# A change to a kernel

A Trainium2 kernel in raw Bass. Each change is traced through the code before it is run; then its result is given, and at the end why.

## The inputs

The reference program's inputs, by name, type and shape:

~~~text
x: float32 [128, 32, 512]
cond_128: float32 [128, 128]
fside_S_0: float32 [32]
L0_cond_W0: float32 [128, 128]
L0_cond_b0: float32 [128]
L0_cond_W1: float32 [128, 128]
L0_cond_b1: float32 [128]
L0_cond_W2: float32 [128, 8]
L0_cond_b2: float32 [8]
L0_cond_weight: float32 [8, 32, 32, 1]
L0_cond_bias_k: float32 [8, 32]
L0_attn_Wq: float32 [512, 512]
L0_attn_Wk: float32 [512, 128]
L0_attn_Wv: float32 [512, 128]
L0_attn_Wo: float32 [512, 512]
L0_cond2_weight: float32 [32, 8, 9]
L0_cond2_c_weight: float32 [32, 128]
L0_ffn_base_W: float32 [512, 512]
L0_ffn_base_b: float32 [512]
L0_ffn_router_W: float32 [15, 512]
L0_ffn_router_b: float32 [15]
L0_ffn_A: float32 [8, 16, 512]
L0_ffn_B: float32 [8, 512, 16]
L0_ffn_expert_map: int32 [15]
~~~

## The kernel

This version passes the check below. Parts that the changes do not touch are left out, as marked.

~~~python
from contextlib import ExitStack
import numpy as np
import concourse.bass as bass
from concourse import mybir
F32 = mybir.dt.float32
F32R = mybir.dt.float32r
BF16 = mybir.dt.bfloat16
I32 = mybir.dt.int32
ALU = mybir.AluOpType
ACT = mybir.ActivationFunctionType
AX = mybir.AxisListType
P = 128
B = 128
S = 32
D = 512
NB = P // S
G = B // NB
HD = 16
HALF = HD // 2
NKV = 8
NQ = 4
HK = NKV // 2
KC = D // P
PH = 4
TAPS = 9
PAD = 4
SHIFTS = 3
CG = 8
NE = 8
RANK = 16
NR = 2 * NE - 1
NAR = 144
# ... lines 33 to 36 left out
C_ID = 0
# ... lines 38 to 41 left out
C_SIN = C_COS + HD
C_E = C_SIN + HD
C_N = C_E + NE
def constants():
# ... lines 46 to 50 left out
    for b in range(NB):
        c[r, C_KV + HK * b + (r // HD + 2 * (b % 2)) % HK] = 1
    c[r, C_SEQ + r // S] = 1
    inv = (np.float32(1) / np.float32(10000.0) ** (np.arange(0, HD, 2, dtype=np.float32) / np.float32(HD))).astype(np.float32)
# ... lines 55 to 57 left out
    c[:, C_E:C_N] = np.arange(NE)
# ... lines 59 to 61 left out
def peeled(t, n):
    return isinstance(t, int) and t == n
def wait(eng, sem, count):
    if not isinstance(count, int) or count > 0:
        eng.wait_ge(sem, count)
def build(nc, x, cond, fside, cW0, cb0, cW1, cb1, cW2, cb2, cweight, cbias, Wq, Wk, Wv, Wo,
          convw, convc, baseW, baseb, routerW, routerb, loraA, loraB, emap, const, out):
    with ExitStack() as ctx:
        def sb(name, shape, dt=F32):
            return ctx.enter_context(nc.sbuf_tensor(name, shape, dt))
        def sem(name):
            return ctx.enter_context(nc.semaphore(name))
        cst = sb("cst", [P, C_N])
        ident = cst[:, C_ID:C_ID + P]
# ... lines 76 to 81 left out
        wo_hi = sb("wo_hi", [P, NQ, D], F32R)
        wo_lo = sb("wo_lo", [P, NQ, D], F32R)
        ffn_hi = sb("ffn_hi", [P, PH, D + NAR], F32R)
        ffn_lo = sb("ffn_lo", [P, PH, D + NAR], F32R)
        base_hi, ar_hi = ffn_hi[:, :, 0:D], ffn_hi[:, :, D:D + NAR]
        base_lo, ar_lo = ffn_lo[:, :, 0:D], ffn_lo[:, :, D:D + NAR]
# ... lines 88 to 90 left out
        mixb = sb("mixb", [P, B * S])
        scratch = sb("scratch", [P, B * S])
        convW = sb("convW", [SHIFTS * S, S // CG, PH, CG])
        biasT = sb("biasT", [P, B])
        basebB = sb("basebB", [P, D])
        routerbB = sb("routerbB", [P, NR])
        emapB = sb("emapB", [P, NR], I32)
        emapF = sb("emapF", [P, NR])
        expert = sb("expert", [P, NE, NR])
        raw = sb("raw", [P, 4096 + 3 * D])
# ... lines 101 to 108 stand in the diff
        raw2 = sb("raw2", [P, 4 * D])
        rawo = raw2[:, :].rearrange("p (g n) -> p g n", g=NQ)
        x1c = raw2[:, D:2 * D].rearrange("p (j n) -> p j n", j=PH)
        x1b = raw2[:, 2 * D:3 * D].rearrange("p (j n) -> p j n", j=PH)
        outS = raw2[:, 3 * D:4 * D]
        raw3 = sb("raw3", [P, 4 * D])
        rawbase = raw3[:, :].rearrange("p (j n) -> p j n", j=PH)
# ... lines 116 to 150 left out
        cvR = sb("cvR", [S, PH, SHIFTS, CG, PH])
        warm = sb("warm", [P, 1])
        zero = sb("zero", [P, 1])
# ... lines 154 to 160 left out
        qT = qk_t[:, 0:D].rearrange("p (b g q) -> p b g q", b=NB, g=NQ)
        kT = qk_t[:, D:2 * D].rearrange("p (b k m) -> p b k m", b=NB, k=HK)
        vS = sb("vS", [P, P])
        vB = sb("vB", [P, NB, 2, 2 * HD])
        mx = sb("mx", [P, NB * NKV])
        sm = sb("sm", [P, NB * NKV])
        rz = sb("rz", [P, NB * NKV])
        oT_hi = sb("oT_hi", [P, NQ, NB, S], F32R)
        oT_lo = sb("oT_lo", [P, NQ, NB, S], F32R)
        x1p = sb("x1p", [P, PH, P + 2])
        x1 = x1p[:, :, 1:P + 1]
# ... lines 172 to 174 left out
        arS = sb("arS", [P, NAR])
        lg = sb("lg", [P, NR])
        ex = sb("ex", [P, NR])
# ... lines 178 to 181 left out
        rest = sb("rest", [P, NR])
        sel = sb("sel", [P, NR])
        selE = sb("selE", [P, NE, NR])
        we = sb("we", [P, NE])
        hw = sb("hw", [P, NE, RANK])
        hwT_hi = sb("hwT_hi", [P, P], F32R)
        hwT_lo = sb("hwT_lo", [P, P], F32R)
        mixb_dram = nc.dram_tensor("mixb_dram", [B, S], F32, kind="Internal").ap()
        v_dram = nc.dram_tensor("v_dram", [P, P], F32, kind="Internal").ap()
        x1_dram = nc.dram_tensor("x1_dram", [NB * PH, CG * PH, P + 2], F32, kind="Internal").ap()
        mixw_dram = nc.dram_tensor("mixw_dram", [B, S, S], F32, kind="Internal").ap()
        bank = [ctx.enter_context(nc.psum_tensor(f"bank{i}", [P, 512], F32)) for i in range(0)]
        ps = ctx.enter_context(nc.psum_tensor("ps", [P, 8, 512], F32))
        names = ("const cond cc fside cW0 cW1 cW2 cb0 cb1 cb2 cbias cw cwL wq0 wq1 wq2 wq3 wkv wo base A B R convw basebB "
                 "routerbB emap").split()
        ld = {n: sem("ld_" + n) for n in names}
        cT_ps, cT_sb, cc_ps, cc_sb = sem("cT_ps"), sem("cT_sb"), sem("cc_ps"), sem("cc_sb")
        mixb_in2, wq_lo_pool, pads_sb, q_ps = sem("mixb_in2"), sem("wq_lo_pool"), sem("pads_sb"), sem("q_ps")
        h1_ps, h1_sb, h2_ps, h2_sb = sem("h1_ps"), sem("h1_sb"), sem("h2_ps"), sem("h2_sb")
        lg_ps, aM, aE, aZ, att_sb = sem("lg_ps"), sem("aM"), sem("aE"), sem("aZ"), sem("att_sb")
        attT_ps, attT_sb = sem("attT_ps"), sem("attT_sb")
        aggb_ps, aggb_sb = sem("aggb_ps"), sem("aggb_sb")
        aggb_dram, mixb_in = sem("aggb_dram"), sem("mixb_in")
        cwI_sb, cvR_sb, cv_ps = sem("cwI_sb"), sem("cvR_sb"), sem("cv_ps")
        warm_sb, aggw_ps, aggw_act, aggw_dve = sem("warm_sb"), sem("aggw_ps"), sem("aggw_act"), sem("aggw_dve")
        mixw_zero, mixw_out1, mixw_out, mixw0_sb = sem("mixw_zero"), sem("mixw_out1"), sem("mixw_out"), sem("mixw0_sb")
        mixw_in2, mixw_in = sem("mixw_in2"), sem("mixw_in")
        cwB_sb, cwR_ps, attE0, weighed_sb, mix0_sb = sem("cwB_sb"), sem("cwR_ps"), sem("attE0"), sem("weighed_sb"), sem("mix0_sb")
        biasR_sb, ones_sb, mixb0_ps, mixb0_sb = sem("biasR_sb"), sem("ones_sb"), sem("mixb0_ps"), sem("mixb0_sb")
        baseT_ps, arT_ps, loraT_ps = sem("baseT_ps"), sem("arT_ps"), sem("loraT_ps")
# ... lines 212 to 218 stand in the diff
        qkv_ps, rope_t, qk_sb = sem("qkv_ps"), sem("rope_t"), sem("qk_sb")
        vS_sb, v_out, vB_in = sem("vS_sb"), sem("v_out"), sem("vB_in")
        qT_ps, kT_ps, qT_sb, kT_sb = sem("qT_ps"), sem("kT_ps"), sem("qT_sb"), sem("kT_sb")
        s_ps, mx_sb, sx_sb, p_sb = sem("s_ps"), sem("mx_sb"), sem("sx_sb"), sem("p_sb")
        sm_sb, rz_sb, pn0_sb, pn_sb = sem("sm_sb"), sem("rz_sb"), sem("pn0_sb"), sem("pn_sb")
        pT_ps, pT_sb, o_ps = sem("pT_ps"), sem("pT_sb"), sem("o_ps")
        oT_hi_sb, oT_hi_dve, oT_lo_sb = sem("oT_hi_sb"), sem("oT_hi_dve"), sem("oT_lo_sb")
        wo_ps, x1_sb, x1b_sb, x1c_sb = sem("wo_ps"), sem("x1_sb"), sem("x1b_sb"), sem("x1c_sb")
        z_ps, zs_sb, z_hi_sb, z_lo_sb = sem("z_ps"), sem("zs_sb"), sem("z_hi_sb"), sem("z_lo_sb")
        convW_sb, fsideR_sb = sem("convW_sb"), sem("fsideR_sb")
        ar_ps, ar_sb, lg_sb, top_sb = sem("ar_ps"), sem("ar_sb"), sem("lg_sb"), sem("top_sb")
        ex_sb, top2_sb, rest_sb, sel_sb, selE_sb = sem("ex_sb"), sem("top2_sb"), sem("rest_sb"), sem("sel_sb"), sem("selE_sb")
        we_sb, hw_sb, hwT_ps, hwT_hi_sb, hwT_lo_sb = sem("we_sb"), sem("hw_sb"), sem("hwT_ps"), sem("hwT_hi_sb"), sem("hwT_lo_sb")
        ffn_ps, last_ps, last_sb, out_sb = sem("ffn_ps"), sem("last_ps"), sem("last_sb"), sem("out_sb")
# ... lines 233 to 236 left out
        def load_mixw(eng, lo, hi, done):
            for b in range(NB):
                eng.dma_start(mixw[S * b:S * (b + 1), lo:hi, b, :],
                              mixw_dram.rearrange("(g b) i o -> b i g o", b=NB)[b, :, lo:hi, :]).then_inc(done, 16)
        def iterate(eng, steps):
            for t in range(-1, 4):
                steps(t)
            with eng.Fori(4, G - 1) as t:
                steps(t)
# ... lines 246 to 252 stand in the diff
            return w[:, :, :, :].rearrange("p g (b a) q -> p a g b q", a=2)[:, a, :, :, :]
        def value_bank(a, t):
            if peeled(t, G - 1):
                return (4, 0)[a]
            return (4, 7)[a]
        def heads_ps(a, t):
            return ps[:, value_bank(a, t), 0:2 * P].rearrange("p (b g q) -> p g b q", b=NB // 2, g=NQ)
        block = ctx.enter_context(nc.Block())
        @block.sync
        def _(sp):
# ... lines 263 to 268 left out
            sp.dma_start(ccS[:, :], convc).then_inc(ld["cc"], 16)
            sp.dma_start(fsideS[:, :], fside.rearrange("(a o) -> a o", a=1)).then_inc(ld["fside"], 16)
            sp.wait_ge(ld["cW1"], 16)
            sp.wait_ge(ld["cb1"], 16)
            sp.dma_start(xm[:, :], group(x_g, 0)).then_inc(xm_in, 16)
            for c in range(KC):
# ... lines 275 to 296 stand in the diff
            def load_values(u):
                sp.wait_ge(v_out, 16 * (u + 1))
                for k in range(HK):
                    at = HD * (k % 2)
                    sp.dma_start(vB[S * k:S * (k + 1), :, :, at:at + HD].rearrange("m b h d -> m (b h) d"),
                                 v_dram.rearrange("(m b) (h k d) -> k m (b h) d", b=NB, h=2, d=HD)[k]).then_inc(vB_in, 16)
            sp.wait_ge(pads_sb, 1)
            store_values(0)
            load_values(0)
# ... lines 306 to 317 stand in the diff
            def load_bias(u):
                sp.dma_start(mixb[:, bass.ds(u * P, P)],
                             mixb_dram.rearrange("(g b) s -> g (b s)", b=NB)[bass.ds(u, 1), :].rearrange("a n -> (a n)")
                             .partition_broadcast(P)).then_inc(mixb_in2, 16)
            def steps(t):
                if live(t + 2) and not peeled(t, 0):
                    sp.wait_ge(y_ps, t + 2)
                    sp.dma_start(xm[:, :], group(x_g, t + 2)).then_inc(xm_in, 16)
                if peeled(t, G - 1):
                    load_values(t)
                if live(t - 1):
                    sp.wait_ge(x1_out, 16 * t)
                    for s in range(SHIFTS):
                        sp.dma_start(xc[S * s:S * (s + 1), :, :],
# ... lines 332 to 337 stand in the diff
                    store_output(t)
                if live(t + 1):
                    store_values(t + 1)
                if live(t):
                    sp.wait_ge(x1_sb, t + 1)
                    sp.dma_start(x1_dram.rearrange("q (i j) n -> (q i) j n", j=PH), x1p[:, :, :]).then_inc(x1_out, 16)
# ... lines 344 to 355 left out
        def _(pe):
# ... lines 357 to 367 left out
            nc.tensor.transpose(ps[:, 0, 0:P], condS[:, :], ident).then_inc(cT_ps, 1)
# ... lines 369 to 375 left out
            for h in range(2):
                last = mm(ps[:, 6, h * P:(h + 1) * P], cwB[:, h, :, :].rearrange("p b i -> p (b i)"), ident,
# ... lines 378 to 386 left out
            nc.tensor.transpose(ps[0:2 * S, 0, 0:P], attP[:, :, :].rearrange("p h k -> p (h k)"), ident).then_inc(attT_ps, 1)
# ... lines 388 to 397 left out
                    rows = slice(S * h, S * h + NCOND)
                    mm(ps[:, 6 + h, :], attT[rows, :], cwI[rows, :, :].rearrange("k i o -> k (i o)"),
                       start=True, stop=True).then_inc(aggw_ps, 1)
            def keep_warm(products):
                for _ in range(products):
                    mm(ps[:, 0, :], wo_hi[:, 0, 0:P], wo_hi[:, 1, :], start=True, stop=True)
# ... lines 404 to 411 stand in the diff
                                                   ident)
                    last.then_inc(baseT_ps, 1)
            def prepare_ar():
                pe.wait_ge(ld["A"], 16)
                pe.wait_ge(ld["R"], 16)
                pe.wait_ge(aggw_act, 1)
                pe.wait_ge(aggw_dve, 1)
                for j in range(PH):
                    at = ps[:, 6 + j // 2, :].rearrange("p (c n) -> p c n", c=2)[:, j % 2, :]
                    nc.tensor.transpose(at[:, 0:P], rawA.rearrange("o (p j) -> o j p", j=PH)[:, j, :], ident)
                    last = nc.tensor.transpose(at[:, P:P + NR],
                                               rawR[0:NR, :].rearrange("o (p j) -> o j p", j=PH)[:, j, :],
                                               cst[0:NR, C_ID:C_ID + NR])
                    if j % 2:
                        last.then_inc(arT_ps, 1)
            def prepare_conv():
                pe.wait_ge(cvR_sb, 1)
                for j in range(PH):
                    nc.tensor.transpose(ps[0:SHIFTS * S, 3, j * S:(j + 1) * S],
                                        cvR[:, j, :, :, :].rearrange("o s i a -> o (s i a)"),
                                        cst[0:S, C_ID:C_ID + S])
                pe.wait_ge(fsideR_sb, 1)
                pe.wait_ge(ones_sb, 1)
                mm(ps[:, 3, P:P + B], ccT[:, :, :, :].rearrange("p g j o -> p (g j o)"), condT[:, :], start=True, stop=False)
# ... lines 436 to 445 stand in the diff
                wait(pe, out_sb, u - 3)
                for c in range(KC):
                    last = mm(ps[:, 2, c * P:(c + 1) * P], xm[:, c * P:(c + 1) * P],
                              mixw[:, bass.ds(u, 1), :, :].rearrange("p a b o -> p (a b o)"),
                              start=True, stop=True)
                last.then_inc(y_ps, 1)
# ... lines 452 to 492 left out
            def project(u):
                pe.wait_ge(oT_hi_sb, u + 1)
                pe.wait_ge(oT_hi_dve, u + 1)
                wait(pe, x1_sb, u)
                for n, (a, b) in enumerate(((oT_hi, wo_hi), (oT_hi, wo_lo), (oT_lo, wo_hi))):
                    if n == 2:
                        pe.wait_ge(oT_lo_sb, u + 1)
                    for g in range(NQ):
                        last = mm(ps[:, 3, :], a[:, g, :, :].rearrange("p b q -> p (b q)"), b[:, g, :],
                                  start=(n == 0 and g == 0), stop=(n == 2 and g == NQ - 1))
                last.then_inc(wo_ps, 1)
            def transpose_qk(t):
# ... lines 505 to 507 left out
                nc.tensor.transpose(ps[:, 5, 0:P], qk[:, D:D + P], ident).then_inc(kT_ps, 1)
                for g in range(NQ):
                    last = nc.tensor.transpose(ps[:, 4, g * P:(g + 1) * P], qk[:, g * P:(g + 1) * P], ident)
                last.then_inc(qT_ps, 1)
            def feed_forward(u):
# ... lines 513 to 516 left out
                for n, (a, b) in enumerate(terms):
                    last = mm(ps[:, 7, 0:D - BASE6 + NAR], a, b[:, BASE6:D + NAR], start=(n == 0), stop=(n == len(terms) - 1))
# ... lines 519 to 524 left out
            def last_feed_forward():
# ... lines 526 to 528 left out
                for n, (a, b) in enumerate(high):
                    mm(ps[:, 7, 0:NAR], a, b[:, D:D + NAR], start=(n == 0), stop=False)
                pe.wait_ge(z_lo_sb, G)
                for n, (a, b) in enumerate(low):
                    last = mm(ps[:, 7, 0:NAR], a, b[:, D:D + NAR], start=False, stop=(n == PH - 1))
# ... lines 534 to 559 left out
            def transpose_z(u):
                pe.wait_ge(zs_sb, u + 1)
                for b in range(NB):
                    last = nc.tensor.transpose(ps[:, 3 if peeled(u, G - 1) else 7, b * P:(b + 1) * P], zs[:, b * P:(b + 1) * P], ident)
                last.then_inc(zT_ps, 1)
            def transpose_p(t):
# ... lines 566 to 569 left out
                for b in range(NB):
                    for h in range(2):
                        at = 2 * (b % 2) + h
                        last = nc.tensor.transpose(ps[:, 2 + 2 * (b // 2), at * P:(at + 1) * P],
                                                   pr[:, (NB * h + b) * P:(NB * h + b + 1) * P], ident)
                    if b % 2:
                        last.then_inc(pT_ps, 1)
            def values(t):
# ... lines 578 to 585 stand in the diff
                for b in range(NB):
                    for h in range(2):
                        for r in range(2):
                            rows = slice(2 * S * r, 2 * S * (r + 1))
                            to = S * (2 * h + (r + b) % 2)
                            last = mm(ps[to:to + S, value_bank(b % 2, t), b // 2 * P:(b // 2 + 1) * P],
                                      vB[rows, b, h, :], prT[rows, 2 * b + h, :], start=True, stop=True)
                last.then_inc(o_ps, 1)
            def transpose_hw(u):
# ... lines 595 to 606 stand in the diff
                    transpose_z(t - 2)
                if peeled(t, G + 1):
                    lora(t - 3)
                if peeled(t, -1):
                    pe.wait_ge(mixw0_sb, 1)
                if peeled(t, 3):
                    pe.wait_ge(mixw_in, 16 * NB)
                if peeled(t, 0):
                    pe.wait_ge(mixw_in2, 16 * NB)
                if live(t + 1):
                    mix(t + 1)
                if peeled(t, -1):
                    first_bias()
                    mixing_weights()
                if peeled(t, 2):
# ... lines 622 to 629 stand in the diff
                    last_feed_forward()
                if live(t + 1):
                    queries(t + 1)
                    keys_values(t + 1)
                if peeled(t, -1):
                    prepare_conv()
                if peeled(t, 0):
                    pe.wait_ge(convW_sb, 1)
                if peeled(t, G - 1):
                    pe.wait_ge(sx_sb, 2 * G)
# ... lines 640 to 648 stand in the diff
                    keep_warm(4)
                    conv(t - 1)
                if live(t - 2):
                    transpose_hw(t - 2)
                if peeled(t, G + 1):
                    keep_warm(2)
                    last_lora()
                if live(t - 1) and not peeled(t, G):
# ... lines 657 to 662 stand in the diff
                    pe.wait_ge(wo_hi_sb, NQ)
                    pe.wait_ge(wo_lo_sb, NQ)
                if live(t):
                    project(t)
                if peeled(t, G - 1):
                    lora(t - 2)
            iterate(pe, steps)
        @block.scalar
        def _(act):
# ... lines 672 to 694 left out
            for c in range(KC):
                act.wait_ge(ld[f"wq{c}"], 16)
                copy(wqkv_hi[:, c, 0:D].rearrange("p (g k d) -> p g k d", g=NQ, k=NKV),
                     rawq[:, c, :].rearrange("p (k g d) -> p g k d", k=NKV, g=NQ)).then_inc(wqkv_hi_sb, 1)
            def prepare_kv():
                act.wait_ge(ld["wkv"], 32)
                copy(wqkv_hi[:, :, D:D + 2 * P], rawkv).then_inc(wqkv_hi_sb, 1)
# ... lines 702 to 707 stand in the diff
                act.wait_ge(mixw_zero, 1)
                act.wait_ge(mixw_out1, 16)
                load_mixw(act, 1, 4, mixw_in2)
            def prepare_wo(heads):
                act.wait_ge(ld["wo"], 16 * NKV)
                for g in heads:
                    copy(wo_hi[:, g, :].rearrange("p (j n) -> p j n", j=PH),
                         rawo[:, g, :].rearrange("p (n j) -> p j n", j=PH)).then_inc(wo_hi_sb, 1)
            def prepare_base(phases):
                for j in phases:
                    act.wait_ge(baseT_ps, j + 1)
                    copy(base_hi[:, j, :], ps[:, base_bank(j), :]).then_inc(base_hi_sb, 1)
# ... lines 720 to 722 left out
            def prepare_ar():
                for h in range(2):
                    act.wait_ge(arT_ps, h + 1)
                    act.wait_ge(pads_sb, 1)
                    copy(ar_hi[:, 2 * h:2 * h + 2, 0:P + NR],
                         ps[:, 6 + h, :].rearrange("p (c n) -> p c n", c=2)[:, :, 0:P + NR]).then_inc(ar_hi_sb, 1)
            def exponentials(t, h):
                act.wait_ge(sx_sb, 2 * t + 1 + h)
                nc.scalar.activation(pr[:, D * h:D * (h + 1)], sx[:, D * h:D * (h + 1)], ACT.Exp, scale=HD ** -0.5).then_inc(p_sb, 1)
            def keep_values():
                for b in range(NB):
                    rows = slice(S * b, S * (b + 1))
                    if b % 2 == 0:
                        copy(vS[rows, :], ps[rows, 1, P:2 * P])
                        continue
                    pairs, pairs_ps = (w.rearrange("p (h r d) -> p r h d", h=2, r=2) for w in (vS[rows, :], ps[rows, 1, P:2 * P]))
                    for r in range(2):
                        last = copy(pairs[:, r, :, :], pairs_ps[:, 1 - r, :, :])
                last.then_inc(vS_sb, 1)
            def transposed_p(t, h):
                act.wait_ge(pT_ps, 2 * t + 1 + h)
                copy(prT[:, 4 * h:4 * h + 4, :].rearrange("p k n -> p (k n)"), ps[:, 2 + 2 * h, :]).then_inc(pT_sb, 1)
            def high_hwT(t):
                act.wait_ge(hwT_ps, t - 1)
                copy(hwT_hi[:, :], ps[:, 7, 0:P]).then_inc(hwT_hi_sb, 1)
            def next_y_hi(u):
# ... lines 749 to 771 stand in the diff
                    exponentials(t, 0)
                if live(t - 2):
                    act.wait_ge(ar_ps, t - 1)
                    at = 0 if peeled(t, G + 1) else D - BASE6
                    copy(arS[:, :], ps[:, 7, at:at + NAR]).then_inc(ar_sb, 1)
                if live(t):
                    exponentials(t, 1)
                if live(t - 2):
# ... lines 780 to 788 stand in the diff
                    transposed_p(t, 1)
                if live(t - 2) and not peeled(t, G - 1):
                    high_hwT(t)
                if live(t) and not peeled(t, G - 1):
                    transposed_p(t, 1)
                if live(t):
                    act.wait_ge(o_ps, t + 1)
# ... lines 796 to 803 stand in the diff
            iterate(act, steps)
# ... lines 805 to 812 stand in the diff
                                      ).then_inc(cwI_sb, 1)
            pool.wait_ge(cwI_sb, 2)
            nc.gpsimd.memset(ones8, 1.0).then_inc(ones_sb, 1)
# ... lines 816 to 827 stand in the diff
                nc.gpsimd.tensor_tensor(wqkv_lo[:, c, 0:D].rearrange("p (g k d) -> p g k d", g=NQ, k=NKV),
                                        rawq[:, c, :].rearrange("p (k g d) -> p g k d", k=NKV, g=NQ),
                                        wqkv_hi[:, c, 0:D].rearrange("p (g k d) -> p g k d", g=NQ, k=NKV).bitcast(F32),
                                        ALU.subtract).then_inc(wq_lo_pool, 1)
            pool.wait_ge(ld["wkv"], 32)
            pool.wait_ge(wqkv_hi_sb, KC + 1)
            nc.gpsimd.tensor_tensor(wqkv_lo[:, :, D:D + 2 * P], rawkv, wqkv_hi[:, :, D:D + 2 * P].bitcast(F32),
                                    ALU.subtract).then_inc(wq_lo_pool, 1)
            def prepare_wo(heads):
                for g in heads:
                    pool.wait_ge(wo_hi_sb, g + 1)
                    nc.gpsimd.tensor_tensor(wo_lo[:, g, :].rearrange("p (j n) -> p j n", j=PH),
                                            rawo[:, g, :].rearrange("p (n j) -> p j n", j=PH),
                                            wo_hi[:, g, :].rearrange("p (j n) -> p j n", j=PH).bitcast(F32),
                                            ALU.subtract).then_inc(wo_lo_sb, 1)
            def first_half(t):
                p3 = pr[:, 0:D].rearrange("p (h m) -> p h m", m=S)
                pool.wait_ge(rz_sb, 2 * t + 1)
                nc.gpsimd.tensor_tensor(p3, p3, rz[:, 0:16].unsqueeze(2).broadcast_to([P, 16, S]), ALU.mult).then_inc(pn0_sb, 1)
            def steps(t):
                if live(t + 1) and not peeled(t, -1):
# ... lines 849 to 855 stand in the diff
                if peeled(t, 0):
                    prepare_wo((2, 3))
                if live(t + 1) and not peeled(t, -1):
                    pool.wait_ge(rope_t, 2 * (t + 2))
                    nc.gpsimd.tensor_tensor(qk[:, :], t1, t2[:, :], ALU.add).then_inc(qk_sb, 1)
                if live(t - 1):
                    wait(pool, out_sb, t - 1)
                    pool.wait_ge(x1c_sb, t)
                    if peeled(t, 1):
                        pool.wait_ge(pads_sb, 1)
                    nc.gpsimd.tensor_tensor(x1b, x1c, zero[:, :].unsqueeze(2).broadcast_to([P, PH, P]), ALU.add).then_inc(x1b_sb, 1)
                if live(t):
                    pool.wait_ge(x1_sb, t + 1)
# ... lines 869 to 874 left out
        def _(dve):
# ... lines 876 to 882 left out
            for h in range(2):
                v.memset(query16[h * P // 2 + S:(h + 1) * P // 2, :], 0.0)
                rows = slice(h * P // 2, h * P // 2 + S)
                v.tensor_copy(query16[rows, :].rearrange("p (g q) -> p g q", q=S),
                              cst[rows, C_ID + h * P // 2:C_ID + h * P // 2 + S].unsqueeze(1).broadcast_to([S, NQ, S]))
# ... lines 888 to 927 left out
            def prepare_q(c):
                dve.wait_ge(ld[f"wq{c}"], 16)
                dve.wait_ge(wqkv_hi_sb, c + 1)
                minus(wqkv_lo[:, c, 0:D].rearrange("p (g k d) -> p g k d", g=NQ, k=NKV),
                      rawq[:, c, :].rearrange("p (k g d) -> p g k d", k=NKV, g=NQ),
                      wqkv_hi[:, c, 0:D].rearrange("p (g k d) -> p g k d", g=NQ, k=NKV)).then_inc(wqkv_lo_sb, 1)
            def first_y_lo():
                dve.wait_ge(y_hi_sb, 1)
                minus(y_lo[:, :], ys[:, :], y_hi[:, :]).then_inc(y_lo_sb, 1)
            def keep_mixing_weights():
                dve.wait_ge(aggw_ps, 2)
                v.tensor_copy(aggS[:, S // 2:S, :].rearrange("p i o -> p (i o)"), ps[:, 7, :]).then_inc(aggw_dve, 1)
            def order_taps():
                dve.wait_ge(ld["convw"], 16)
                dve.wait_ge(cvZ_sb, 1)
                taps = cvS[:, :].rearrange("o (i k) -> o i k", i=CG)
                for j in range(PH):
                    for s in range(SHIFTS):
                        at = PH * s - j
                        lo, hi = max(0, -at), min(PH, TAPS - at)
                        last = v.tensor_copy(cvR[:, j, s, :, lo:hi], taps[:, :, at + lo:at + hi])
# ... lines 949 to 952 left out
            def prepare_conv():
                dve.wait_ge(cv_ps, 1)
                v.tensor_copy(biasT[:, :], ps[:, 3, P:P + B])
                v.tensor_copy(convW[:, :, :, :], ps[0:SHIFTS * S, 3, 0:PH * S].rearrange("p (j g o) -> p g j o", j=PH, o=CG)
                              ).then_inc(convW_sb, 1)
            def prepare_base(phases):
# ... lines 959 to 964 stand in the diff
                dve.wait_ge(emapF_sb, 1)
                v.tensor_tensor(selE[:, :, :], emapF[:, :].unsqueeze(1).broadcast_to([P, NE, NR]),
                                cst[:, C_E:C_E + NE].unsqueeze(2).broadcast_to([P, NE, NR]), ALU.is_equal).then_inc(emapF_sb, 1)
                dve.wait_ge(emapF_sb, 2)
                v.tensor_scalar(expert[:, :, :], selE[:, :, :], LORA_SCALE, None, ALU.mult).then_inc(emapF_sb, 1)
            def prepare_lora():
                dve.wait_ge(lora_hi_sb, 1)
                minus(lora_lo[:, :], ps[:, 6, :], lora_hi[:, :]).then_inc(lora_lo_sb, 1)
            def prepare_ar():
                for h in range(2):
                    dve.wait_ge(ar_hi_sb, h + 1)
                    last = minus(ar_lo[:, 2 * h:2 * h + 2, 0:P + NR],
                                 ps[:, 6 + h, :].rearrange("p (c n) -> p c n", c=2)[:, :, 0:P + NR],
                                 ar_hi[:, 2 * h:2 * h + 2, 0:P + NR])
                last.then_inc(prep_sb, 1)
                dve.wait_ge(ld["routerbB"], 16)
            def route(u):
                dve.wait_ge(ar_sb, u + 1)
                v.tensor_tensor(lg[:, :], arS[:, P:P + NR], routerbB[:, :], ALU.add).then_inc(lg_sb, 1)
                dve.wait_ge(lg_sb, u + 1)
                v.tensor_reduce(top[:, :], lg[:, :], AX.X, ALU.max, negate=True).then_inc(top_sb, 1)
            def route2(u):
# ... lines 987 to 998 left out
                v.tensor_tensor(selE[:, :, :], sel[:, :].unsqueeze(1).broadcast_to([P, NE, NR]), expert[:, :, :],
# ... lines 1000 to 1003 left out
                v.scalar_tensor_tensor(hw[:, :, :], arS[:, 0:P].rearrange("p (e r) -> p e r", e=NE), exR[:, :],
                                       we[:, :].unsqueeze(2).broadcast_to([P, NE, RANK]), ALU.mult, ALU.mult
                                       ).then_inc(hw_sb, 1)
            def rope(t, n, ready, at, width):
                dve.wait_ge(ready, t + 1)
                wait(dve, qk_sb, t)
                h = width // HD
                src, a, b = (w.rearrange("p (h d) -> p h d", d=HD) for w in
                             (ps[:, n, 0:width], t1[:, at:at + width], t2[:, at:at + width]))
                v.tensor_tensor(a, src, cst[:, C_COS:C_SIN].unsqueeze(1).broadcast_to([P, h, HD]), ALU.mult)
# ... lines 1014 to 1017 left out
                last.then_inc(rope_t, 1)
# ... lines 1019 to 1073 left out
            def steps(t):
                if live(t):
                    keys(t)
                if live(t - 1):
# ... lines 1078 to 1081 left out
                    v.tensor_tensor(x1, ps[:, 3, :].rearrange("p (j n) -> p j n", j=PH),
                                    xr[:, :].rearrange("p (n j) -> p j n", j=PH), ALU.add).then_inc(x1_sb, 1)
                if live(t - 2):
                    dve.wait_ge(z_hi_sb, t - 1)
                    minus(z_lo[:, :, :].rearrange("p j (q o) -> p j q o", o=CG), z_transposed(t - 2),
                          z_hi[:, :, :].rearrange("p j (q o) -> p j q o", o=CG)).then_inc(z_lo_sb, 1)
                if peeled(t, G) or peeled(t, G + 1):
# ... lines 1089 to 1106 stand in the diff
                if peeled(t, 2):
                    prepare_lora()
# ... lines 1109 to 1119 stand in the diff
                    rope(t + 1, 1, qkv_ps, D, P)
                    dve.wait_ge(rope_t, 2)
                    v.tensor_tensor(qk[:, :], t1, t2[:, :], ALU.add).then_inc(qk_sb, 1)
                    prepare_conv()
                if live(t - 2) and not (peeled(t, G - 1) or peeled(t, G)):
                    low_hwT(t)
                if live(t + 1) and not peeled(t, -1):
# ... lines 1127 to 1138 stand in the diff
_INS = ["x", "cond_128", "fside_S_0", "L0_cond_W0", "L0_cond_b0", "L0_cond_W1", "L0_cond_b1", "L0_cond_W2",
        "L0_cond_b2", "L0_cond_weight", "L0_cond_bias_k", "L0_attn_Wq", "L0_attn_Wk", "L0_attn_Wv", "L0_attn_Wo",
        "L0_cond2_weight", "L0_cond2_c_weight", "L0_ffn_base_W", "L0_ffn_base_b", "L0_ffn_router_W",
        "L0_ffn_router_b", "L0_ffn_A", "L0_ffn_B", "L0_ffn_expert_map"]
def kernel(**inputs):
    import concourse.bacc as bacc
    from concourse.bass_utils import run_bass_kernel_spmd
# ... lines 1146 to 1152 left out
    out = nc.dram_tensor("out", (B, S, D), F32, kind="ExternalOutput").ap()
# ... lines 1154 to 1156 left out
~~~

## The check

Each version is built for the chip and then run in the instruction-level simulator with its race detector on. The run must end, and the outputs must be finite and agree with the reference within bounds. A version can fail by a data race, a semaphore race, a deadlock, NaN or inf, wrong values, a read of memory that it has not written, or a refusal by the build. The simulator fills memory that was never written with NaN and refuses most reads of bytes that still belong to an earlier tile.

## Change 1, to the kernel above

~~~diff
--- before.py
+++ after.py
@@ -101,8 +101,9 @@
         rawq = raw[:, 0:2048].rearrange("p (c n) -> p c n", c=KC)
         rawkv = raw[:, 2048:3072].rearrange("p (c n) -> p c n", c=KC)
         rawA = raw[:, 3072:3584]
-        rawB = raw[:, 3584:4096].rearrange("p (j e r) -> p j e r", e=NE, j=PH)
+        rawB = raw[:, 3584:4096].rearrange("p (e j r) -> p e j r", e=NE, j=PH)
         rawR = raw[:, 4096:4608]
+        phB = raw[:, 4608:5120].rearrange("p (j e r) -> p j e r", e=NE, j=PH)
         sx = raw[:, 0:1024]
         pr = raw[:, 1024:2048]
         prT = raw[:, 2048:3072].rearrange("p (k n) -> p k n", k=NKV)
@@ -212,7 +213,7 @@
         base_hi_sb, base_lo_sb = sem("base_hi_sb"), sem("base_lo_sb")
         ar_hi_sb, ar_lo_sb, lora_hi_sb, lora_lo_sb = sem("ar_hi_sb"), sem("ar_lo_sb"), sem("lora_hi_sb"), sem("lora_lo_sb")
         wqkv_hi_sb, wqkv_lo_sb, wo_hi_sb, wo_lo_sb = sem("wqkv_hi_sb"), sem("wqkv_lo_sb"), sem("wo_hi_sb"), sem("wo_lo_sb")
-        emapF_sb, prep_sb = sem("emapF_sb"), sem("prep_sb")
+        emapF_sb, prep_sb, phB_sb = sem("emapF_sb"), sem("prep_sb"), sem("phB_sb")
         xm_in, xr_in, out_st = sem("xm_in"), sem("xr_in"), sem("out_st")
         x1_out, xc_in, zT_ps, x1pad_sb, cvZ_sb = sem("x1_out"), sem("xc_in"), sem("zT_ps"), sem("x1pad_sb"), sem("cvZ_sb")
         y_ps, ys_sb, y_hi_sb, y_lo_sb = sem("y_ps"), sem("ys_sb"), sem("y_hi_sb"), sem("y_lo_sb")
@@ -246,7 +247,7 @@
             for t in range(G - 1, G + 2):
                 steps(t)
         def base_bank(j):
-            return (6, 5, 6, 7)[j]
+            return (6, 7, 3, 2)[j]
         def z_transposed(u):
             return ps[:, 3 if peeled(u, G - 1) else 7, :].rearrange("p (q j o) -> p j q o", j=PH, o=CG)
         def heads(w, a):
@@ -275,22 +276,18 @@
                 sp.dma_start(rawq[:, c, :], Wq[c * P:(c + 1) * P, :]).then_inc(ld[f"wq{c}"], 16)
             sp.dma_start(rawkv[:, :, 0:P], Wk.rearrange("(c p) n -> p c n", p=P)).then_inc(ld["wkv"], 16)
             sp.dma_start(rawkv[:, :, P:2 * P], Wv.rearrange("(c p) n -> p c n", p=P)).then_inc(ld["wkv"], 16)
+            for k in range(NKV):
+                sp.dma_start(rawo[HD * k:HD * (k + 1), :, :],
+                             Wo.rearrange("(k g d) n -> k d g n", k=NKV, g=NQ)[k]).then_inc(ld["wo"], 16)
             sp.dma_start(rawA, loraA.rearrange("e r l -> (e r) l")).then_inc(ld["A"], 16)
             sp.dma_start(rawR[0:NR, :], routerW).then_inc(ld["R"], 16)
-            for j in range(PH):
-                sp.dma_start(rawB[:, j, :, :], loraB.rearrange("e (p j) r -> j p e r", j=PH)[j]).then_inc(ld["B"], 16)
             sp.wait_ge(y_ps, 1)
             sp.dma_start(xm[:, :], group(x_g, 1)).then_inc(xm_in, 16)
             sp.wait_ge(aggb_sb, 1)
             sp.dma_start(mixb_dram, aggb[:, :]).then_inc(aggb_dram, 16)
-            for k in range(NKV):
-                sp.dma_start(rawo[HD * k:HD * (k + 1), :, :],
-                             Wo.rearrange("(k g d) n -> k d g n", k=NKV, g=NQ)[k]).then_inc(ld["wo"], 16)
             mixb_row = mixb_dram.rearrange("b s -> (b s)")
             sp.wait_ge(aggb_dram, 16)
             sp.dma_start(mixb[:, P:4 * P], mixb_row[P:4 * P].partition_broadcast(P)).then_inc(mixb_in, 16)
-            sp.wait_ge(mixw_in2, 16 * NB)
-            sp.dma_start(rawbase, baseW.rearrange("(p j) l -> p j l", j=PH)).then_inc(ld["base"], 16)
             def store_values(u):
                 sp.wait_ge(vS_sb, u + 1)
                 sp.dma_start(v_dram.rearrange("(m b) c -> b m c", b=NB), vS[:, :]).then_inc(v_out, 16)
@@ -306,12 +303,11 @@
             sp.dma_start(xr[:, :], group(x_g, 0)).then_inc(xr_in, 16)
             sp.wait_ge(y_ps, 2)
             sp.dma_start(xm[:, :], group(x_g, 2)).then_inc(xm_in, 16)
+            sp.dma_start(rawbase, baseW.rearrange("(p j) l -> p j l", j=PH)).then_inc(ld["base"], 16)
             sp.wait_ge(mixw_zero, 1)
             sp.wait_ge(aggw_act, 1)
             sp.wait_ge(aggw_dve, 1)
             sp.dma_start(mixw_dram[4 * NB:B, :, :], aggS[4 * NB:B, :, :]).then_inc(mixw_out, 16)
-            sp.wait_ge(mixw_out, 16)
-            load_mixw(sp, 4, G, mixw_in)
             def store_output(t):
                 sp.wait_ge(out_sb, t - 1)
                 sp.dma_start(group(out_g, t - 2), outS).then_inc(out_st, 16)
@@ -332,6 +328,11 @@
                                      x1_dram[:, :, s:s + P].rearrange("q r n -> r q n")).then_inc(xc_in, 16)
                 if live(t) and not peeled(t, 0) and not peeled(t, G - 1):
                     load_values(t)
+                if peeled(t, 1):
+                    sp.dma_start(rawB.rearrange("p e j r -> p e (j r)"), loraB.rearrange("e (p j) r -> p e (j r)", j=PH)
+                                 ).then_inc(ld["B"], 16)
+                    sp.wait_ge(mixw_out, 16)
+                    load_mixw(sp, 4, G, mixw_in)
                 if peeled(t, G):
                     store_output(t - 1)
                 if live(t - 2) and not peeled(t, G - 1):
@@ -404,8 +405,8 @@
             def prepare_base(phases):
                 pe.wait_ge(ld["base"], 16)
                 for j in phases:
-                    if j >= 2:
-                        pe.wait_ge(base_lo_sb, j - 1)
+                    if j == 2:
+                        pe.wait_ge(x1_sb, 1)
                     for jo in range(PH):
                         last = nc.tensor.transpose(ps[:, base_bank(j), jo * P:(jo + 1) * P],
                                                    rawbase[:, jo, :].rearrange("o (p j) -> o j p", j=PH)[:, j, :],
@@ -436,10 +437,10 @@
                 mm(ps[:, 3, P:P + B], fsideR[:, :, :, :].rearrange("p g j o -> p (g j o)"), ones8[0:1, :], start=False, stop=True
                    ).then_inc(cv_ps, 1)
             def prepare_lora():
-                pe.wait_ge(ld["B"], 16 * PH)
+                pe.wait_ge(phB_sb, 1)
                 for j in range(PH):
                     last = nc.tensor.transpose(ps[:, 6, j * P:(j + 1) * P],
-                                               rawB[:, j, :, :].rearrange("p e r -> p (e r)"), ident)
+                                               phB[:, j, :, :].rearrange("p e r -> p (e r)"), ident)
                 last.then_inc(loraT_ps, 1)
             def mix(u):
                 pe.wait_ge(xm_in, 16 * (u + 1))
@@ -578,8 +579,10 @@
                 pe.wait_ge(vB_in, 16 * HK * (t + 1))
                 if live(t - 2) and not peeled(t, G - 1):
                     pe.wait_ge(hwT_lo_sb, t - 1)
+                if peeled(t, 0):
+                    pe.wait_ge(prep_sb, 1)
                 if peeled(t, 1):
-                    pe.wait_ge(base_lo_sb, PH)
+                    pe.wait_ge(base_lo_sb, 3)
                 pe.wait_ge(pT_sb, 2 * t + 2)
                 if not isinstance(t, int):
                     mm(ps[0:S, 4, 0:2], convW[:, 0, :, :].rearrange("p j o -> p (j o)"), xc[:, 0, 0:2], start=True, stop=True)
@@ -595,12 +598,8 @@
                 pe.wait_ge(hw_sb, u + 1)
                 nc.tensor.transpose(ps[:, 7, 0:P], hw[:, :, :].rearrange("p e r -> p (e r)"), ident).then_inc(hwT_ps, 1)
             def steps(t):
-                if peeled(t, 1):
-                    pe.wait_ge(base_lo_sb, 2)
                 if live(t):
                     transpose_qk(t)
-                if peeled(t, 0):
-                    prepare_ar()
                 if peeled(t, 2):
                     pe.wait_ge(base_lo_sb, PH)
                 if live(t - 2):
@@ -622,8 +621,10 @@
                     prepare_lora()
                 if live(t):
                     scores(t)
+                if peeled(t, 0):
+                    prepare_ar()
                 if peeled(t, 1):
-                    prepare_base((2, 3))
+                    prepare_base((0, 1, 2))
                 if live(t - 2) and not peeled(t, G + 1):
                     feed_forward(t - 2)
                 if peeled(t, G + 1):
@@ -640,9 +641,6 @@
                     keep_warm(6)
                 if live(t):
                     transpose_p(t)
-                if peeled(t, 0):
-                    pe.wait_ge(prep_sb, 1)
-                    prepare_base((0, 1))
                 if peeled(t, G - 1):
                     values(t)
                 if peeled(t, G):
@@ -657,6 +655,8 @@
                     conv(t - 1)
                 if live(t) and not peeled(t, G - 1):
                     values(t)
+                if peeled(t, 1):
+                    prepare_base((3,))
                 if live(t - 2) and not (isinstance(t, int) and t >= G - 1):
                     lora(t - 2)
                 if peeled(t, 0):
@@ -702,6 +702,7 @@
             def keep_mixing_weights():
                 act.wait_ge(aggw_ps, 1)
                 copy(aggS[:, 0:S // 2, :].rearrange("p i o -> p (i o)"), ps[:, 6, :]).then_inc(aggw_act, 1)
+            def pass_mixing_weights():
                 act.wait_ge(aggw_act, 1)
                 act.wait_ge(aggw_dve, 1)
                 act.dma_start(mixw_dram[NB:4 * NB, :, :], aggS[NB:4 * NB, :, :]).then_inc(mixw_out1, 16)
@@ -749,23 +750,24 @@
                 act.wait_ge(ys_sb, u + 1)
                 copy(y_hi[:, :], ys[:, :]).then_inc(y_hi_sb, 1)
             def steps(t):
+                if peeled(t, 0):
+                    act.wait_ge(rope_t, 2)
+                    keep_values()
                 if live(t):
                     act.wait_ge(qT_ps, t + 1)
                     copy(qT, ps[:, 4, :].rearrange("p (g b q) -> p b g q", g=NQ, b=NB)).then_inc(qT_sb, 1)
                 if live(t - 2):
                     act.wait_ge(zT_ps, t - 1)
                     copy(z_hi[:, :, :].rearrange("p j (q o) -> p j q o", o=CG), z_transposed(t - 2)).then_inc(z_hi_sb, 1)
-                if peeled(t, 0):
-                    act.wait_ge(rope_t, 2)
-                    keep_values()
-                    prepare_ar()
                 if live(t + 1):
                     next_y_hi(t + 1)
                 if peeled(t, 0):
+                    prepare_wo((2, 3))
+                if peeled(t, -1):
+                    keep_mixing_weights()
+                    prepare_kv()
+                    pass_mixing_weights()
                     prepare_wo((0, 1))
-                if peeled(t, -1):
-                    prepare_kv()
-                    keep_mixing_weights()
                 if peeled(t, 2):
                     prepare_lora()
                 if live(t):
@@ -780,9 +782,9 @@
                     act.wait_ge(top_sb, t - 1)
                     nc.scalar.activation(ex[:, :], lg[:, :], ACT.Exp, bias=top[:, :], accum_out=exZ[:, :]).then_inc(ex_sb, 1)
                 if peeled(t, 0):
-                    prepare_wo((2, 3))
+                    prepare_ar()
                 if peeled(t, 1):
-                    prepare_base((2, 3))
+                    prepare_base((0, 1, 2))
                 if live(t):
                     transposed_p(t, 0)
                 if live(t) and peeled(t, G - 1):
@@ -796,8 +798,8 @@
                     copy(heads(oT_hi, 0), heads_ps(0, t)).then_inc(oT_hi_sb, 1)
                 if peeled(t, G - 1):
                     high_hwT(t)
-                if peeled(t, 0):
-                    prepare_base((0, 1))
+                if peeled(t, 1):
+                    prepare_base((3,))
                 if live(t + 1) and not peeled(t, -1):
                     act.wait_ge(rope_t, 2 * (t + 2))
                     keep_values()
@@ -805,8 +807,15 @@
         @block.gpsimd
         def _(pool):
             nc.gpsimd.memset(mixw[:, :, :, :], 0.0).then_inc(mixw_zero, 1)
+            nc.gpsimd.memset(zero[:, :], 0.0)
+            nc.gpsimd.memset(vB[:, :, :, :], 0.0)
+            nc.gpsimd.memset(x1p[:, :, :], 0.0)
+            nc.gpsimd.memset(cvR[:, :, :, :, :], 0.0).then_inc(cvZ_sb, 1)
+            nc.gpsimd.memset(ar_hi[:, :, P + NR:NAR].bitcast(F32), 0.0)
+            nc.gpsimd.memset(ar_lo[:, :, P + NR:NAR].bitcast(F32), 0.0).then_inc(pads_sb, 1)
             pool.wait_ge(ld["cw"], 32)
             pool.wait_ge(mixw_zero, 1)
+            pool.wait_ge(pads_sb, 1)
             for h in range(2):
                 rows = slice(S * h, S * h + NCOND)
                 nc.gpsimd.tensor_copy(cwI[rows, :, :], cwS[rows, :, S // 2 * h:S // 2 * (h + 1)].rearrange("k o i -> k i o")
@@ -816,12 +825,6 @@
             pool.dma_start(emapB[:, :], emap.partition_broadcast(P)).then_inc(ld["emap"], 16)
             pool.dma_start(routerbB[:, :], routerb.partition_broadcast(P)).then_inc(ld["routerbB"], 16)
             pool.dma_start(basebB[:, :], baseb.partition_broadcast(P)).then_inc(ld["basebB"], 16)
-            nc.gpsimd.memset(zero[:, :], 0.0)
-            nc.gpsimd.memset(vB[:, :, :, :], 0.0)
-            nc.gpsimd.memset(x1p[:, :, :], 0.0)
-            nc.gpsimd.memset(cvR[:, :, :, :, :], 0.0).then_inc(cvZ_sb, 1)
-            nc.gpsimd.memset(ar_hi[:, :, P + NR:NAR].bitcast(F32), 0.0)
-            nc.gpsimd.memset(ar_lo[:, :, P + NR:NAR].bitcast(F32), 0.0).then_inc(pads_sb, 1)
             for c in (1, 3):
                 pool.wait_ge(ld[f"wq{c}"], 16)
                 pool.wait_ge(wqkv_hi_sb, c + 1)
@@ -849,7 +852,7 @@
                     pool.wait_ge(y_hi_sb, t + 2)
                     nc.gpsimd.tensor_tensor(y_lo[:, :], ys[:, :], y_hi[:, :].bitcast(F32),
                                             ALU.subtract).then_inc(y_lo_sb, 1)
-                if peeled(t, 0):
+                if peeled(t, -1):
                     prepare_wo((0, 1))
                 if live(t):
                     first_half(t)
@@ -959,6 +962,9 @@
                 for j in phases:
                     dve.wait_ge(base_hi_sb, j + 1)
                     minus(base_lo[:, j, :], ps[:, base_bank(j), :], base_hi[:, j, :]).then_inc(base_lo_sb, 1)
+            def order_lora():
+                dve.wait_ge(ld["B"], 16)
+                v.tensor_copy(phB, rawB.rearrange("p e j r -> p j e r")).then_inc(phB_sb, 1)
             def prepare_experts():
                 dve.wait_ge(ld["emap"], 16)
                 v.tensor_copy(emapF[:, :], emapB[:, :]).then_inc(emapF_sb, 1)
@@ -1089,18 +1095,16 @@
                     output(t - 1)
                 if peeled(t, -1):
                     prepare_q(0)
-                    prepare_q(2)
                     first_mixing_bias()
                     dve.wait_ge(mixb0_sb, 1)
                 if peeled(t, 0):
                     dve.wait_ge(mixb_in, 16)
                 if live(t + 1):
                     next_y(t + 1)
-                if peeled(t, 0):
-                    prepare_ar()
                 if peeled(t, -1):
+                    prepare_q(2)
+                    first_y_lo()
                     keep_bias()
-                    first_y_lo()
                     keep_mixing_weights()
                     order_taps()
                     prepare_experts()
@@ -1109,11 +1113,13 @@
                 if live(t):
                     softmax(t)
                     normalize(t)
+                if peeled(t, 0):
+                    prepare_ar()
                 if live(t - 2):
                     route(t - 2)
                     route2(t - 2)
                 if peeled(t, 1):
-                    prepare_base((2, 3))
+                    prepare_base((0, 1, 2))
                 if live(t + 1):
                     rope(t + 1, 0, q_ps, 0, D)
                 if peeled(t, -1):
@@ -1127,12 +1133,13 @@
                     rope(t + 1, 1, qkv_ps, D, P)
                 if live(t):
                     low_oT(t)
-                if peeled(t, 0):
-                    prepare_base((0, 1))
                 if live(t - 1):
                     conv_bias(t)
                 if peeled(t, G - 1) or peeled(t, G):
                     low_hwT(t)
+                if peeled(t, 1):
+                    prepare_base((3,))
+                    order_lora()
                 if live(t - 2) and not (peeled(t, G - 1) or peeled(t, G)):
                     output(t)
             iterate(dve, steps)
~~~

### Trace

1. Hunks, in order.
- `rawB` becomes (e j r) order in raw[3584:4096]. New `phB` takes raw[4608:5120], with new semaphore `phB_sb`.
- `base_bank` goes from (6,5,6,7) to (6,7,3,2).
- SP: Wo load moved ahead of A; B now one DMA at t=1; base load after `y_ps` 2; `load_mixw(sp, 4, G)` moved to t=1.
- PE: `prepare_base` waits `x1_sb` 1 for j=2 and is called (0,1,2) then (3,) at t=1. `prepare_ar` follows scores(0). values(0) waits `prep_sb`, values(1) waits `base_lo_sb` 3. `prepare_lora` reads `phB`.
- ACT: `keep_mixing_weights` split and moved; `keep_values`, `prepare_wo`, `prepare_ar` and `prepare_base` moved.
- Pool: memsets moved before `cwI`; `prepare_wo((0, 1))` moved to t=-1.
- DVE: `order_lora` added; `prepare_q(2)`, `first_y_lo`, `prepare_ar`, `prepare_base` moved.

2. LoRA layout. The source "e (p j) r -> p e (j r)" has 4*16 = 64 contiguous floats for each p and e. The destination is [128, 8, 64] in the same order. `order_lora` copies "p e j r -> p j e r" into `phB`, so phB[p,j,e,r] = loraB[e, 4p+j, r], the value the old four DMAs placed. There is one DMA, and `dve.wait_ge(ld["B"], 16)` is its full count. The copy is fp32 SBUF to SBUF on DVE with three free dimensions. `prepare_lora` at t=2 waits `phB_sb` 1, incremented once at the end of DVE t=1. The values agree.

3. Is raw[4608:5120] free? raw has 4096+1536 = 5632 columns, so `phB` is in bounds. `rawR` ends at 4608 and `rawB` ends at 4096; `sx`, `pr`, `prT` end at 3072. No printed view overlaps. Other views may stand in the omitted declarations, so this stays a residual risk.

4. Wo load. It fills raw2, formerly after `aggb_sb`, now straight after Wk/Wv. The printed aliases `x1c`, `x1b`, `outS` are first written in later groups. PE waits `wo_hi_sb` 4 and `wo_lo_sb` 4 before project(0), and x1 of group 0 needs that product, so both readers of `rawo` precede them. Any early occupant of raw2 would be in omitted lines.

5. Base load. Does dropping `mixw_in2` lose an order? SP now issues it after `sp.wait_ge(y_ps, 2)`. PE's mix(1), which gives `y_ps` 2, follows `pe.wait_ge(mixw_in2, 16 * NB)` at t=0. The old order is therefore implied.

6. `mixw`. SP stores mixw_dram[4NB:B] before the loop. At t=1 it waits `mixw_out` 16 and reads groups 4 to G-1. PE waits `mixw_in` 16*NB at t=3, before mix(4). SP had waited `mixw_zero` earlier, so the memset is ordered too. SP's t=1 earlier waits are `y_ps` 3 from mix(2), `x1_out` 16 and `v_out` 32; none depends on `mixw_in` or `ld["B"]`. This closes.

7. t=-1 on ACT: y_hi(0), then `aggw_ps` 1, kv copy, then `aggw_act` and `aggw_dve`. PE gives `aggw_ps` in `mixing_weights`, before queries(0) and before keys_values(0), which needs the kv copy. DVE reaches `keep_mixing_weights` after next_y(0), prepare_q(2), first_y_lo and keep_bias. `first_y_lo` needs `y_hi_sb` 1, already issued by ACT. prepare_q(2) needs `wqkv_hi_sb` 3 from ACT's preface. ACT's `prepare_wo((0, 1))` needs eight DMAs that SP issues before its `y_ps` 1 wait. Pool's `prepare_wo((0, 1))` needs `wo_hi_sb` 1 and 2 from that. No cycle appears.

8. Pool memsets. The targets `zero`, `vB`, `x1p`, `cvR` and the ar pads are separate tensors. They now run earlier, so `cvZ_sb` and `pads_sb` come earlier. `cwI` waits `ld["cw"]`, `mixw_zero` and `pads_sb`, all satisfiable without PE.

9. t=0, banks 6 and 7. PE `prepare_ar` follows scores(0) and waits `aggw_act` and `aggw_dve`. ACT copies after exponentials(0,1), DVE subtracts after normalize(0), then `prep_sb` 1. Could values(0) write bank 7 under that? `pe.wait_ge(prep_sb, 1)` precedes its matmuls. DVE's softmax needs scores, issued before the ar transposes; ACT's exponentials need softmax; its ar copies come next and then `transposed_p`. All progress. The counts `wo_hi_sb` (0,1) then (2,3) stay in order on ACT and Pool.

10. `keep_values` at t=0 moves before the qT copy. It waits `rope_t` 2, reached in DVE's t=-1 by two ropes, so DVE has finished bank 1 before ACT reads it.

11. t=1, j=0,1,2 in banks 6, 7, 3. Bank 6's ar readers are done by `prep_sb`. Bank 7 was values(0), read by the DVE copy and the low part; project(0) waited `oT_hi_dve` 1 and `oT_lo_sb` 1. Bank 3 was project(0), read by x1; j=2 waits `x1_sb` 1, which DVE gives near the start of t=1. The bank of scores is in omitted lines. ACT copies after exponentials(1), DVE subtracts after normalize(1), both downstream of scores(1), already issued. values(1) waits `base_lo_sb` 3, so banks 7 and 3 are free for values(1) and project(1). Conv(0) lies between; its bank is not printed, but bank 3 is held by j=2 then, so the verdict assumes conv lies elsewhere.

12. j=3 in bank 2. It follows values(1), which waited `pT_sb` 4, so ACT has read transposed p from bank 2. ACT copies after its oT copy; DVE subtracts after low_oT(1) and conv_bias(1). At t=2 PE waits `base_lo_sb` 4 before mix(3) writes bank 2. `baseT_ps` reaches 1,2,3,4 in phase order, matching `j + 1`. With base no longer transposed at t=0, bank 5 needs no guard and the removed wait for 2 at t=1 protects nothing.

13. DVE at the end of t=1 waits `ld["B"]`, issued by SP after load_values(1). SP reaches it through `x1_sb` 1, `y_ps` 3 and vS of group 1, all earlier. This does not deadlock.

14. No certain fault was found. The riskiest new access is the base transpose into bank 3 at t=1, closed before it by `pe.wait_ge(x1_sb, 1)` and after it by `pe.wait_ge(base_lo_sb, 3)`. The remaining risk lies in omitted aliases of raw and raw2 and the banks of scores and conv. The forecast is a pass.

Verdict before the run: it passes the check (chance of passing: 75 in 100).

### Result

The version passed the check. It also gave the right result on a Trainium2 chip.

## Why change 1 passed

A near version deadlocked:

~~~text
DeadlockException: Deadlock detected!
simulate(): machine quiescent with 20 timeline(s) still parked — deadlock:
  core 0 I-124: parked on SemWait { wait: SyncWait { sync_type: semaphore, id: 203, ant_name: Some("vS_sb"), wait_mode: sem_ge_imm, wait_value: Some(3), wait_reg: None }, receive_overhead_ns: 0 }
  core 0 I-1401: parked on SemWait { wait: SyncWait { sync_type: semaphore, id: 172, ant_name: Some("baseT_ps"), wait_mode: sem_ge_imm, wait_value: Some(4), wait_reg: None }, receive_overhead_ns: 8 }
[cut]
~~~

From that version to this one:

~~~diff
--- before.py
+++ after.py
@@ -656,4 +656,6 @@
                 if live(t) and not peeled(t, G - 1):
                     values(t)
+                if peeled(t, 1):
+                    prepare_base((3,))
                 if live(t - 2) and not (isinstance(t, int) and t >= G - 1):
                     lora(t - 2)
~~~

The easiest break is the fourth base transpose, j = 3, because it needs partners on three engines. In iteration 1, PE issues `prepare_base((3,))` after `values(t)`. Its `last.then_inc(baseT_ps, 1)` is the fourth increment, after three from `prepare_base((0, 1, 2))`.

ACT meets it with `act.wait_ge(baseT_ps, j + 1)`, which is 4. DVE then adds the fourth `base_lo_sb`, and PE waits for `PH` = 4 at iteration 2. Bank 2 is free by then: `pe.wait_ge(pT_sb, 2 * t + 2)` in `values(1)` means ACT has copied the transposed probabilities out, and `mix(3)` comes only after the `PH` wait.

The near version differs by this PE call alone. Its count stops at 3, and the message shows a timeline parked on `baseT_ps` at 4 (I-1401, likely ACT's copy for j = 3).

ACT's `keep_values()` for group 2 comes after that wait. It therefore never gives the third `vS_sb`, and I-124, likely SP's `store_values(2)`, parks on 3. The message cuts the other timelines. The code gives the rule: each wait needs as many issued increments, none of them behind the wait itself.

The trace in hindsight. Step 12 decided it: it counted `baseT_ps` to 4 in phase order and placed j = 3 after the reads of bank 2. One step has false words. Step 4 says `x1c`, `x1b`, `outS` are "first written in later groups". Pool's `if live(t - 1)` with `pool.wait_ge(x1c_sb, t)` makes `x1b` first written at iteration 1, for group 0; its closing by project(0) still holds. Steps 3, 4 and 11 rested on left-out lines: aliases of `raw` and `raw2`, and the banks of scores and conv. The pass in the simulator with its race detector leaves no such fault shown, and the chip run gave the right result. Step 14 put the greatest risk in bank 3, while the near version broke at the fourth `baseT_ps`.

To carry over. When a preparation step is split and moved across engines, count the producer's increments per phase against each consumer's wait. Check too that the producer's call is issued without needing anything behind the consumer's wait, and that its bank's earlier readers are already awaited.
